# A change to a kernel

A Trainium2 kernel in Tile. Each change is traced through the code before it is run; then its result is given, and at the end why.

## The inputs

From the reference program:

~~~python
kernel_name = 'mk_xattn_ffn_d4_seqx_r4_9437e5'
~~~

The reference program's inputs, by name, type and shape:

~~~text
x: float32 [16, 256, 256]
ctx_1024: float32 [16, 256, 256]
mask_BxS2_ik0: int32 [16, 256]
L0_xattn_Wq: float32 [256, 256]
L0_xattn_Wk: float32 [256, 256]
L0_xattn_Wv: float32 [256, 256]
L0_ffn_Wg: float32 [8, 256]
L0_ffn_ln_scale: float32 [8, 256]
L0_ffn_ln_bias: float32 [8, 256]
L0_ffn_W1: float32 [8, 256, 64]
L0_ffn_b1: float32 [8, 64]
L0_ffn_W2: float32 [8, 64, 256]
L0_ffn_b2: float32 [8, 256]
L1_xattn_w_q: float32 [256, 256]
L1_xattn_w_kv: float32 [256, 512]
L1_xattn_w_proj: float32 [256, 256]
L1_xattn_b_proj: float32 [256]
L1_xattn_g_x: float32 [256]
L1_xattn_b_x: float32 [256]
L1_xattn_g_kv: float32 [256]
L1_xattn_b_kv: float32 [256]
L1_ffn_Wg: float32 [256, 16]
L1_ffn_W1: float32 [16, 256, 1024]
L1_ffn_A1: float32 [16, 256, 16]
L1_ffn_B1: float32 [16, 16, 1024]
L1_ffn_W2: float32 [16, 1024, 256]
L1_ffn_A2: float32 [16, 1024, 16]
L1_ffn_B2: float32 [16, 16, 256]
L2_xattn_Wq: float32 [256, 256]
L2_xattn_bq: float32 [256]
L2_xattn_Wk: float32 [256, 256]
L2_xattn_bk: float32 [256]
L2_xattn_Wv: float32 [256, 256]
L2_xattn_bv: float32 [256]
L2_xattn_Wo: float32 [256, 256]
L2_xattn_bo: float32 [256]
L2_ffn_ln1_w: float32 [256]
L2_ffn_c_attn_w: float32 [256, 768]
L2_ffn_c_proj_w: float32 [256, 256]
L2_ffn_ln2_w: float32 [256]
L2_ffn_router_w: float32 [256, 8]
L2_ffn_w1: float32 [256, 4096]
L2_ffn_w2: float32 [4096, 256]
L3_xattn_g1: float32 [256]
L3_xattn_b1: float32 [256]
L3_xattn_g2: float32 [256]
L3_xattn_b2: float32 [256]
L3_xattn_Wq: float32 [256, 512]
L3_xattn_Wkv: float32 [256, 1024]
L3_xattn_Wout: float32 [512, 256]
L3_xattn_bout: float32 [256]
L3_ffn_weight: float32 [256, 256]
L3_ffn_bias: float32 [256]
~~~

## The kernel

This version passes the check below. Parts that the changes do not touch are left out, as marked.

~~~python
from contextlib import ExitStack, contextmanager
import ml_dtypes
import numpy as np
import concourse.bass as bass
import concourse.tile as tile
from concourse import bass_isa, mybir
F32 = mybir.dt.float32
BF16 = mybir.dt.bfloat16
BF = ml_dtypes.bfloat16
I32 = mybir.dt.int32
U32 = mybir.dt.uint32
AF = mybir.ActivationFunctionType
# ... lines 13 to 16 left out
P = 128
B = 16
S = 256
D = 256
NI = S // P
NC = D // P
# ... lines 23 to 26 left out
CAUSAL_FILL = -1e30
FP8_MAX = 448.0
FAR = 2.0 ** 20
def bcast(ap, axis, n):
    ap = ap.unsqueeze(axis)
    shape = list(ap.shape)
    shape[axis] = n
    return ap.to_broadcast(shape)
FILL_ROW = 8
HN, HD = 8, 64
class Stack:
    def __init__(self, ctx, tc, aps):
        self.ctx, self.tc, self.nc, self.a = ctx, tc, tc.nc, aps
        pool = lambda name, bufs, **kw: ctx.enter_context(tc.tile_pool(name=name, bufs=bufs, **kw))
        self.keep = pool("keep", 1)
# ... lines 42 to 46 left out
        self.fetches, self.puts = [], []
    def name(self, what):
        self.uid += 1
        return f"{what}_{self.uid}"
    @contextmanager
    def psum(self, big, out, one):
        with ExitStack() as ctx:
            pool = lambda name, bufs: ctx.enter_context(
                self.tc.tile_pool(name=self.name(name), bufs=bufs, space=bass.MemoryType.PSUM)
            )
            self.ps_big, self.ps_o, self.ps_1 = pool("ps_big", big), pool("ps_o", out), pool("ps_1", one)
            yield
    def tile(self, pool, shape, tag, dtype=F32):
        return pool.tile(shape, dtype, tag=tag, name=self.name(tag))
    def constants(self):
        nc = self.nc
        self.ident = self.tile(self.keep, [P, P], "ident")
        nc.scalar.dma_start(self.ident, self.a["c_ident"])
        self.ones = self.tile(self.keep, [1, P], "ones")
        nc.vector.memset(self.ones, 1.0)
        self.mhalf = self.tile(self.keep, [P, NI], "mhalf")
# ... lines 68 to 74 stand in the diff
        self.sel_col = self.loaded("c_sel_col", [P, 2])
        self.vs = []
        for n in range(3):
            v = self.tile(self.keep, [P, NI, 16, 32], f"v{n}")
            nc.gpsimd.memset(v, 1.0)
            self.vs.append(v)
        self.negs = []
        for n in range(2):
            m = self.tile(self.keep, [P, NI, P], f"neg{n}", BF16)
            nc.vector.memset(m, 0.0)
            r = m.rearrange("p i (j r) -> p i j r", r=32)
            nc.vector.memset(r[:, :, :, FILL_ROW : FILL_ROW + 3], 1.0)
            self.negs.append(m)
        self.spot = self.tile(self.keep, [1, 1], "spot")
    def loaded(self, key, shape, dtype=F32):
        t = self.tile(self.keep, shape, key, dtype)
        self.nc.scalar.dma_start(t, self.a[key])
        return t
    def load_rows(self, first, behind):
        nc = self.nc
        for b in range(first, behind):
            t = self.tile(self.keep, [P, NI, D], f"x{b}")
            nc.sync.dma_start(t, self.a["x"][b].rearrange("(i p) d -> p i d", p=P))
            self.x.append(t)
    def context(self, pool, b):
        t = self.tile(pool, [P, NI, D], "ctx")
# ... lines 101 to 106 left out
    def row(self, pool, key, n=D):
# ... lines 108 to 110 left out
    def row_all(self, pool, key, n=D):
# ... lines 112 to 114 left out
    def matrix(self, pool, src, tag, n):
        t = self.tile(pool, [P, src.shape[0] // P, n], tag)
        self.nc.sync.dma_start(t, src.rearrange("(c p) n -> p c n", p=P))
        return t
    def mean_var(self, pool, src, tag):
        nc = self.nc
        st = self.tile(pool, [P, NI, nc.vector.BN_STATS_DIM], tag + "st")
        mv = self.tile(pool, [P, NI, nc.vector.BN_AGGR_DIM], tag + "mv")
        for i in range(NI):
            nc.vector.bn_stats(st[:, i, :], src[:, i, :])
            nc.vector.bn_aggr(mv[:, i, :], st[:, i, :])
        return mv
    def rstd(self, pool, mv, tag, twice=False):
# ... lines 128 to 130 left out
        if twice:
            nc.gpsimd.tensor_scalar(t, mv[:, :, 1], 1.0 + EPS, EPS * EPS, ALU.mult, ALU.add)
        else:
            nc.gpsimd.tensor_scalar(t, mv[:, :, 1], EPS, None, ALU.add)
        nc.gpsimd.tensor_tensor(r, t, self.mhalf, ALU.pow)
        return r
    def centred(self, pool, src, mv, r, tag):
        t = self.tile(pool, [P, NI, D], tag)
        for i in range(NI):
            self.nc.vector.tensor_scalar(
                t[:, i, :], src[:, i, :], mv[:, i, 0:1], r[:, i : i + 1], ALU.subtract, ALU.mult
            )
        return t
    def transposed(self, src, dst, scale=None, shift=None):
        nc = self.nc
        ps = self.tile(self.ps_1, [P, NC, S], "ps1")
        for c in range(NC):
            for i in range(NI):
                nc.tensor.transpose(
                    ps[:, c, i * P : (i + 1) * P], src[:, i, c * P : (c + 1) * P], self.ident
                )
        if scale is None:
            nc.scalar.copy(dst, ps)
            return
        for c in range(NC):
            nc.scalar.activation(
                dst[:, c, :], ps[:, c, :], AF.Identity,
                bias=0.0 if shift is None else shift[:, c : c + 1], scale=scale[:, c : c + 1],
            )
    def attention16(self, *, after=None, **how):
        nc, tc = self.nc, self.tc
        with ExitStack() as ctx:
            pool = lambda name, bufs: ctx.enter_context(
                tc.tile_pool(name=self.name(name), bufs=bufs, reuse_waits="tile")
            )
            self.att1, self.att, self.att3 = pool("a1", 1), pool("a2", 2), pool("a3", 3)
            self.pTs, self.att6 = pool("a4", 4), pool("a6", 6)
            ctx.enter_context(self.psum(2, 1, 3))
            own = how.get("own", False)
            with tc.manual_schedule(engines=ALL):
                work = [{"b": b} for b in range(B)]
                at = lambda b: work[b] if 0 <= b < B else None
                if not own:
                    for b in range(2):
                        work[b]["ctx"] = self.context(self.att, b)
                if self.ready:
                    self.ready.standing(self.att1)
                for it in range(-3, B + (2 if after else 1)):
                    if self.ready and 0 <= it + 4 < B:
                        self.fetches += self.ready.fetched(it + 4)
                    self.iteration(
                        at(it - 2), at(it - 1), at(it), at(it + 1), at(it + 2), at(it + 3), at(it + 4), after, how
                    )
                while self.puts:
                    self.puts.pop(0)()
        self.ready = None
    def iteration(self, wr, wo_, we, wm, wf, wn, wl, after, how):
        none = iter(())
        f = self.project(wf, **how) if wf else none
        n = self.norm(wn, **how) if wn else none
        r = wr["after"] if wr and after else none
        causal, masked = how.get("causal", False), how.get("masked", False)
        def step(*gs):
            for g in gs:
                next(g, None)
        for s in range(8):
            self.scores(we, wm, s, causal, masked, how["scale"])
# ... lines 198 to 249 stand in the diff
            if wm or wr:
                for jobs in [self.fetches or self.puts] + ([self.puts] if s in (1, 3) else []):
                    if jobs:
                        jobs.pop(0)()
        for go in self.fetches:
            go()
        self.fetches = []
    def norm(self, w, *, own=False, inner=False, q_twice=False, kv_norm=False, masked=False, o_add=None, **_):
        nc, two = self.nc, self.att
        b = w["b"]
        xs = self.x[b]
        if masked:
            w["raw"] = self.tile(self.att1, [P, S], "raw", I32)
            nc.sync.dma_start(w["raw"], self.a["mask_BxS2_ik0"][b].partition_broadcast(P))
        results = self.ready.combine(b) if self.ready else iter(())
        for _ in range(3):
            for _ in range(3):
                next(results, None)
            yield
        mv = self.mean_var(self.att6, xs, "x")
        r = self.rstd(two, mv, "x", q_twice)
        if inner:
            w["mv"], w["r"] = mv, self.rstd(self.att6, mv, "y")
        yield
        w["xn"] = self.centred(two, xs, mv, r, "xn")
        if o_add is not None:
            nc.gpsimd.tensor_tensor(xs, xs, bcast(o_add, 1, NI), ALU.add)
        cn = w.get("ctx")
        if kv_norm:
            cmv = self.mean_var(two, cn, "c")
            r = self.rstd(two, cmv, "c")
        yield
        if kv_norm:
            for i in range(NI):
                nc.vector.tensor_scalar(
                    cn[:, i, :], cn[:, i, :], cmv[:, i, 0:1], r[:, i : i + 1], ALU.subtract, ALU.mult
                )
        yield
    def project(self, w, *, wq, wk, wv, own=False, relu=False, q_scale=None, q_shift=None, kv_scale=None,
                kv_shift=None, q_add=None, k_add=None, v_add=None, masked=False, **_):
        nc, two, three = self.nc, self.att, self.att3
        b = w["b"]
        if masked:
# ... lines 293 to 298 stand in the diff
            self.transposed(w["ctx"], cT, kv_scale, kv_shift)
        yield
        q = self.tile(three, [P, 2, S], "q")
# ... lines 302 to 357 stand in the diff
        t, e, jj = s // 4, s // 2 % 2, s % 2
        rows = lambda j: slice(32 * j, 32 * j + (32 if e else 16))
        group = lambda j: slice(32 * j, 32 * j + 32)
        if we:
            pe = self.tile(self.ps_big, [P, 2, NI, S], "psb")
        if wm:
            pm = self.tile(self.ps_big, [P, 2, NI, S], "psb")
        for i in range(NI):
            at = slice(i * P, (i + 1) * P)
            for u in range(2):
                if we:
                    j = 2 * jj + u
                    q, k = we["q"][e], we["k"]
                    lo = i * P if causal else 0
                    nc.tensor.matmul(
                        pe[:, u, i, lo:S], k[rows(j), t, at], q[rows(j), t, lo:S], start=True, stop=False
                    )
                if wm:
                    j = 2 * (1 - jj) + u
                    q, k = wm["q"][e], wm["k"]
                    hi = (i + 1) * P if causal else S
                    nc.tensor.matmul(
                        pm[:, u, i, 0:hi], q[rows(j), t, at], k[rows(j), t, 0:hi], start=True,
                        stop=not (causal or masked),
                    )
                if we:
                    j = 2 * jj + u
                    sel = self.sel[:, e, :] if not masked else we["fill"][:, e, at]
                    nc.tensor.matmul(
                        pe[:, u, i, lo:S], sel[group(j)], we["negT"][t][group(j), lo:S], start=False, stop=True
                    )
                if wm and masked:
                    j = 2 * (1 - jj) + u
                    nc.tensor.matmul(
                        pm[:, u, i, :], self.fill_ones[group(j)], wm["fill"][group(j), 0, :],
# ... lines 393 to 400 stand in the diff
            if not causal:
                nc.scalar.activation(pT, pe, AF.Exp, scale=scale)
            else:
                for i in range(NI):
                    nc.scalar.activation(
                        pT[:, :, i, i * P : S], pe[:, :, i, i * P : S], AF.Exp, scale=scale
                    )
                    diag = pT[:, :, i, i * P : (i + 1) * P]
                    nc.gpsimd.affine_select(
                        out=diag, in_=diag, pattern=[[0, 2], [1, P]], base=0,
                        channel_multiplier=-1, compare_op=ALU.is_ge, fill=0.0,
                    )
        if wm:
            into = wm["max"][:, t, :, e, 2 * (1 - jj) : 2 * (1 - jj) + 2].rearrange("p i u -> p u i")
            if causal:
                for i in range(NI):
                    nc.vector.tensor_reduce(
                        into[:, :, i], pm[:, :, i, 0 : (i + 1) * P], AX.X, ALU.max, negate=True
                    )
            else:
                nc.vector.tensor_reduce(into, pm, AX.X, ALU.max, negate=True)
    def negated(self, w, t):
        nc = self.nc
        m = w["max"][:, t].rearrange("p i e j -> p i j e")
        rows = self.negs[t].rearrange("p i (j r) -> p i j r", r=32)
        left = m
        for n in range(3):
            into = rows[:, :, :, n : n + 6 : 3]
            nc.vector.tensor_copy(into, left)
            if n < 2:
                r = self.tile(self.att, [P, NI, 4, 2], "left")
                nc.vector.tensor_tensor(r, left, into, ALU.subtract)
                left = r
    def negated_turned(self, w, t):
        nc = self.nc
        ps = self.tile(self.ps_1, [P, S], "ps1", BF16)
        for i in range(NI):
            nc.tensor.transpose(ps[:, i * P : (i + 1) * P], self.negs[t][:, i, :], self.ident_b)
        negT = self.tile(self.att3, [P, S], f"negT{t}", BF16)
        nc.scalar.copy(negT, ps)
        w.setdefault("negT", {})[t] = negT
    def times_v(self, w, g, causal):
# ... lines 443 to 447 left out
        for i in range(NI):
            lo = i * P if causal else 0
# ... lines 450 to 455 left out
        if e == 1:
            uT = self.tile(self.att1, [P, 2, S], "uT")
            nc.scalar.copy(uT, po)
            w["uT", t] = uT
    def quotients(self, w, t):
        nc = self.nc
        if t == 0:
            w["o"] = self.tile(self.att1, [P, NI, D], "o")
        ps = self.tile(self.ps_1, [P, NI, 2, P], "ps1")
        for i in range(NI):
            for e in range(2):
                nc.tensor.transpose(ps[:, i, e, :], w["uT", t][:, e, i * P : (i + 1) * P], self.ident)
        ps = ps.rearrange("p i e (j r) -> p i (e j) r", r=32)
        inv = self.tile(self.small, [P, NI, 8], "inv")
        nc.vector.reciprocal(inv, ps[:, :, :, 16])
        o = w["o"].rearrange("p i (h d) -> p i h d", d=16)
        nc.vector.tensor_tensor(o[:, :, 8 * t : 8 * t + 8, :], ps[:, :, :, 0:16], bcast(inv, 3, 16), ALU.mult)
    def turned(self, w, *, wo=None, **_):
        if wo is None:
            self.nc.vector.tensor_tensor(self.x[w["b"]], self.x[w["b"]], w["o"], ALU.add)
            return
# ... lines 477 to 497 stand in the diff
        nc.gpsimd.tensor_copy(keep, raw)
        nc.gpsimd.tensor_scalar(keep, keep, 0.0, None, ALU.is_equal)
        fill = self.tile(self.att3, [P, 2, S], "fill", BF16)
        for e in range(2):
            nc.gpsimd.tensor_scalar(
                fill[:, e, :], keep, self.fill_col, self.sel_col[:, e : e + 1], ALU.mult, ALU.add
            )
        nc.gpsimd.tensor_scalar(keep, keep, -1.0, 1.0, ALU.mult, ALU.add)
        return keep, fill
    def weights16(self, name, out=True):
        keys = ("wq", "wk", "wv") + (("wo",) if out else ())
        return {k: self.matrix(self.aw, self.a[name + k], k, D) for k in keys}
    def attention64(self, *, after, **how):
        nc, tc = self.nc, self.tc
        with ExitStack() as ctx:
            pool = lambda name, bufs, **kw: ctx.enter_context(
                tc.tile_pool(name=self.name(name), bufs=bufs, reuse_waits="tile", **kw)
            )
            space = dict(space=bass.MemoryType.PSUM)
            self.att1, self.att, self.pTs = pool("a1", 1), pool("a2", 2), pool("a4", 4)
            self.ps_m, self.ps_t, self.ps_1 = pool("ps_m", 2, **space), pool("ps_t", 1, **space), pool("ps_1", 3, **space)
            self.left = iter(())
            with tc.manual_schedule(engines=ALL):
                work = [{"b": b, "P": {}, "PT": {}, "oT": None} for b in range(B)]
                at = lambda b: work[b] if 0 <= b < B else None
                for b in range(2):
                    work[b]["ctx"] = self.context(self.att, b)
                self.ready.standing(self.att1)
                for it in range(-2, B + 2):
                    if 0 <= it + 3 < B:
                        self.fetches += self.ready.fetched(it + 3)
                    self.turn64(at(it - 1), at(it), at(it + 1), at(it + 2), at(it + 3), after, how)
        self.ready = None
    def turn64(self, wo_, we, wf, wn, wl, after, how):
        none = iter(())
        f = self.project64(wf, **how) if wf else none
        n = self.norm64(wn, **how) if wn else none
        def step(*gs):
            for g in gs:
                next(g, None)
        for s in range(8):
            w, t = (wo_, s // 2 + 2) if s < 4 else (we, s // 2 - 2)
            if s % 2 == 0:
                if w:
# ... lines 542 to 555 stand in the diff
                    self.times_v64(w, t)
                if we:
                    self.exponentials64(we, 0)
                step(n)
                if wl and wl["b"] > 1:
                    wl["ctx"] = self.context(self.att, wl["b"])
            elif s == 2:
                step(f)
            elif s == 3:
                if we:
                    self.quotients64(we, 0)
                step(f)
                if w:
                    self.times_v64(w, t)
# ... lines 570 to 578 stand in the diff
                    self.times_v64(w, t)
                if wo_:
                    self.projected64(wo_, 0, **how)
                step(n)
            elif s == 6:
# ... lines 584 to 591 stand in the diff
                    self.times_v64(w, t)
                step(n, self.left)
                if we:
# ... lines 595 to 601 stand in the diff
        self.fetches = []
    def norm64(self, w, *, o_add, **_):
        nc, two = self.nc, self.att
        b = w["b"]
        xs, cn = self.x[b], w["ctx"]
        results = self.ready.combine(b)
        for _ in range(2):
            for _ in range(2):
                next(results, None)
            yield
        mv = self.mean_var(two, xs, "x")
        r = self.rstd(two, mv, "x", True)
        yield
        w["xn"] = self.centred(two, xs, mv, r, "xn")
        nc.gpsimd.tensor_tensor(xs, xs, bcast(o_add, 1, NI), ALU.add)
        cmv = self.mean_var(two, cn, "c")
        r = self.rstd(two, cmv, "c")
        yield
        for i in range(NI):
            nc.vector.tensor_scalar(
                cn[:, i, :], cn[:, i, :], cmv[:, i, 0:1], r[:, i : i + 1], ALU.subtract, ALU.mult
            )
        yield
    def project64(self, w, *, wq, wk, wv, scale, q_scale, q_shift, kv_scale, kv_shift, **_):
# ... lines 626 to 631 stand in the diff
            into = w[key] = self.tile(two, [P, 4, S], key)
            for t in range(0, 4, 2):
                ps = self.tile(self.ps_1, [P, 2, S], "ps1")
                for u in range(2):
                    for c in range(NC):
                        nc.tensor.matmul(
                            ps[:, u, :], m[:, c, (t + u) * P : (t + u + 1) * P], src[:, c, :],
                            start=c == 0, stop=c == NC - 1,
                        )
                if key == "q":
                    nc.scalar.mul(into[:, t : t + 2, :], ps, scale)
                else:
                    nc.scalar.copy(into[:, t : t + 2, :], ps)
                yield
        v = w["v"] = self.tile(two, [P, NI, HN * HD], "v")
        for i in range(NI):
            ps = self.tile(self.ps_1, [P, HN * HD], "ps1")
            for c in range(NC):
                nc.tensor.matmul(ps, cT[:, c, i * P : (i + 1) * P], wv[:, c, :], start=c == 0, stop=c == NC - 1)
            nc.scalar.copy(v[:, i, :], ps)
        w["sum"], w["neg"] = self.tile(two, [P, 4, 2, NI], "sum"), self.tile(two, [P, 4, 2, NI], "neg")
        yield
    def scores64(self, w, t):
        q, k = w["q"], w["k"]
        pm = w["pm"] = self.tile(self.ps_m, [P, 2, NI, S], "psm")
        for i in range(NI):
            for u in range(2):
                rows = slice(HD * u, HD * u + HD)
                self.nc.tensor.matmul(
                    pm[:, u, i, :], q[rows, t, i * P : (i + 1) * P], k[rows, t, :], start=True, stop=True
                )
    def largest64(self, w, t):
        self.nc.vector.tensor_reduce(w["neg"][:, t], w["pm"], AX.X, ALU.max, negate=True)
        w["pm", t] = w["pm"]
    def exponentials64(self, w, t):
        p, pm = self.tile(self.pTs, [P, 2, NI, S], "P"), w.pop(("pm", t))
        w["P"][t] = p
        for u in range(2):
            for i in range(NI):
                self.nc.scalar.activation(
                    p[:, u, i, :], pm[:, u, i, :], AF.Exp, bias=w["neg"][:, t, u, i : i + 1],
                    accum_out=w["sum"][:, t, u, i : i + 1],
                )
    def quotients64(self, w, t):
        nc = self.nc
        inv = self.tile(self.small, [P, 2, NI], "inv")
        nc.vector.reciprocal(inv, w["sum"][:, t])
        p = w["P"][t]
        nc.gpsimd.tensor_tensor(p, p, bcast(inv, 3, S), ALU.mult)
    def turned64(self, w, t, u):
        nc, p = self.nc, w["P"][t]
        if u == 0:
            w["PT"][t] = self.tile(self.att, [P, 2, NI, S], "PT")
        ps = self.tile(self.ps_t, [P, NI, S], "pst")
        for kt in range(NI):
            for i in range(NI):
                nc.tensor.transpose(ps[:, kt, i * P : (i + 1) * P], p[:, u, i, kt * P : (kt + 1) * P], self.ident)
        nc.vector.tensor_copy(w["PT"][t][:, u], ps)
    def times_v64(self, w, t):
        nc = self.nc
        pT = w["PT"].pop(t)
        if t == 0:
            w["oT"] = self.tile(self.att, [P, 4, S], "oT")
        po = self.tile(self.ps_1, [P, S], "ps1")
# ... lines 696 to 701 left out
        nc.scalar.copy(w["oT"][:, t, :], po)
    def projected64(self, w, i, *, wo, **_):
        nc, xs = self.nc, self.x[w["b"]][:, i, :]
        ps = self.tile(self.ps_1, [P, D], "ps1")
        for c in range(4):
            nc.tensor.matmul(ps, w["oT"][:, c, i * P : (i + 1) * P], wo[:, c, :], start=c == 0, stop=c == 3)
        nc.vector.tensor_tensor(xs, ps, xs, ALU.add)
    def weights64(self, pool):
        return {k: self.tile(pool, [P, 4 if k == "wo" else NC, D if k == "wo" else HN * HD], k) for k in ("wq", "wk", "wv", "wo")}
# ... lines 711 to 714 left out
    def layer0(self):
        nc, tc, a = self.nc, self.tc, self.a
        with ExitStack() as ctx:
            own = ctx.enter_context(tc.tile_pool(name="l0", bufs=1))
# ... lines 719 to 734 left out
                ps = self.tile(self.ps_1, [1, 512], "ps1")
# ... lines 736 to 742 left out
            def after(b, rows):
                mv = self.mean_var(self.att, rows, "i")
                rs = self.rstd(self.att, mv, "i", True)
                yield
                xn = self.centred(self.att, rows, mv, rs, "rn")
                yield
                yield from r.route(self.att, b, xn)
            with tc.tile_pool(name="l0w", bufs=1) as one:
# ... lines 751 to 756 left out
    def layer1(self):
        nc, tc, a = self.nc, self.tc, self.a
        with ExitStack() as ctx:
            own = ctx.enter_context(tc.tile_pool(name="l1", bufs=1))
# ... lines 761 to 769 left out
            def low_rank(e, half):
                at = slice(half * 512, half * 512 + 512)
                def first():
# ... lines 773 to 775 left out
                    for c in range(NC):
                        ps = self.tile(self.ps_1, [P, 512], "ps1")
                        nc.tensor.matmul(ps, a1[:, c * P : (c + 1) * P], b1, start=True, stop=True)
                        into = r.w1[:, e, c, at]
                        nc.vector.tensor_tensor(into, ps, into, ALU.add)
                def second():
# ... lines 782 to 784 left out
                    for f in range(0, 4, 2):
                        ps = self.tile(self.ps_1, [P, 2, D], "ps1")
                        for u in range(2):
                            nc.tensor.matmul(ps[:, u, :], a2[:, (f + u) * P : (f + u + 1) * P], b2, start=True, stop=True)
                        into = r.w2[:, e, 4 * half + f : 4 * half + f + 2, :]
                        nc.vector.tensor_tensor(into, ps, into, ALU.add)
                return first, second
            def after(b, rows):
                mv = self.mean_var(self.att, rows, "i")
                rs = self.rstd(self.att, mv, "i")
                yield
                xn = self.centred(self.att, rows, mv, rs, "rn")
                yield
                yield from r.route(self.att, b, xn)
            self.chores += [r.constants, *(load(e) for e in range(4))]
            self.chores += [go for e in range(4) for half in range(2) for go in low_rank(e, half)]
            self.attention16(
                scale=0.25, q_twice=True, q_scale=col("L1_gx"), q_shift=col("L1_bx"), kv_norm=True,
# ... lines 803 to 807 left out
    def layer2_attention(self):
        w = self.next_weights
        with self.tc.tile_pool(name="l2a", bufs=1) as own:
            self.attention16(
                scale=0.25, q_add=self.column(own, "L2_bq", 2), k_add=self.column(own, "L2_bk", 2),
                v_add=self.row_all(own, "L2_bv"), o_add=self.row_all(own, "L2_bo"), **w,
            )
    def layer2_ffn(self, loads):
        nc, tc, a = self.nc, self.tc, self.a
        with ExitStack() as ctx:
            own = ctx.enter_context(tc.tile_pool(name="l2", bufs=1))
# ... lines 819 to 823 left out
            def load(e):
                def go():
                    at = slice(e * 512, e * 512 + 512)
# ... lines 827 to 830 left out
            def after(b, rows):
                mv = self.mean_var(self.att, rows, "i")
                rs = self.rstd(self.att, mv, "i")
                yield
                xn = self.centred(self.att, rows, mv, rs, "rn")
                nc.gpsimd.tensor_tensor(self.x[b], self.x[b], rows, ALU.add)
                yield
                yield from r.route(self.att, b, xn)
# ... lines 839 to 842 left out
    def layer3_attention(self, w):
        nc, a = self.nc, self.a
        with self.tc.tile_pool(name="l3", bufs=1) as own:
            col = lambda key: self.column(own, key, 2)
            def after(b, rows):
                mv = self.mean_var(self.att, rows, "i")
                rs = self.rstd(self.att, mv, "i")
                yield
                xn = self.centred(self.att, rows, mv, rs, "rn")
                yield
                xnT = self.xnT[:, b]
                self.transposed(xn, xnT)
                yield
                nc.vector.tensor_reduce(
                    self.x_maxes[:, b : b + 1], xnT, AX.XY, ALU.max, apply_absolute_value=True
                )
                yield
            self.attention64(
                after=after, scale=0.125, q_scale=col("L3_g1"), q_shift=col("L3_b1"), kv_scale=col("L3_g2"),
# ... lines 862 to 885 left out
    def layer3(self, out, w):
        nc, tc = self.nc, self.tc
        with ExitStack() as ctx:
# ... lines 889 to 891 left out
            wt, bias = self.tile(one, [P, NC, D], "w"), self.tile(one, [P, D], "L3_bias")
            wq = self.tile(one, [P, NC, D], "wq8", BF16)
# ... lines 894 to 904 left out
            two = pool("q2", 2)
            ps_1 = ctx.enter_context(tc.tile_pool(name="psq", bufs=4, space=bass.MemoryType.PSUM))
# ... lines 907 to 926 left out
    def run(self, out):
# ... lines 928 to 934 left out
        with self.tc.tile_pool(name="l3w", bufs=1) as pool:
# ... lines 936 to 938 left out
class Routed:
    rows = B * S
    region = rows + P
    most = 132
    def __init__(self, stack, pool, *, e, k, run, hidden, gate, tag, scale=None):
        self.s, self.nc = stack, stack.nc
        self.e, self.k, self.run, self.hidden, self.scale = e, k, run, hidden, scale
# ... lines 946 to 948 left out
        self.tiles = self.rows * k * run // e // P + (run - 1 if self.by_choice else 0)
        self.all_tiles = self.tiles if self.by_choice else self.rows * min(k, run) // P + run - 1
        tile = lambda shape, name, dtype=F32: s.tile(pool, shape, name, dtype)
        keep = lambda shape, name, dtype=F32: s.tile(s.keep, shape, name + tag, dtype)
# ... lines 953 to 961 left out
        def load(key, shape, dtype=F32, part=None):
            t = self.c[key] = tile(shape, key, dtype)
            src = s.a[f"{key}_{tag}"] if f"{key}_{tag}" in s.a else s.a[key]
# ... lines 965 to 972 left out
        self.next = tile([P, run], "next")
# ... lines 974 to 980 left out
        self.group, self.scatters = "scatters" + tag, []
        self.bound = run * self.region - 1
    def constants(self):
        for t, src in self.todo:
            self.nc.sync.dma_start(t, src)
        self.nc.vector.tensor_copy(self.next, self.c["c_base"])
    def clear(self, pool):
        z = self.s.tile(pool, [P, 4, D], "zeros")
        into = self.s.results.rearrange("(p r) d -> p r d", p=P)
# ... lines 990 to 996 left out
    def route(self, pool, b, xn):
# ... lines 998 to 1000 left out
        xT = s.tile(s.att1, [P, NC, S], "rT")
        s.transposed(xn, xT, self.scale)
        yield
        lg = s.tile(s.ps_1, [P, NI, e], "ps1")
# ... lines 1005 to 1035 left out
        ps = s.tile(s.ps_1, [P, 3, run], "ps1")
# ... lines 1037 to 1086 left out
    def ends(self, pool):
# ... lines 1088 to 1090 left out
        rows, whole = tile([P, run], "rows"), tile([P, run], "whole", I32)
# ... lines 1092 to 1096 left out
        sums, end = tile([P, run, run], "sums"), tile([P, run], "end")
# ... lines 1098 to 1101 left out
        step = tile([P, run], "step")
# ... lines 1103 to 1109 left out
        expert, before, most = tile("expert"), tile("before"), tile("most")
# ... lines 1111 to 1125 left out
    def indices(self, pool, rows, n, end):
# ... lines 1127 to 1129 left out
        shift, edge, more = tile([P, run], "shift"), tile([P, run], "edge"), tile([P, run], "more")
# ... lines 1131 to 1153 left out
        at = tile(list(pos.shape), "at")
# ... lines 1155 to 1159 left out
    def experts(self, func):
# ... lines 1161 to 1169 left out
        with ExitStack() as ctx:
            pool = lambda name, bufs, **kw: ctx.enter_context(tc.tile_pool(name=s.name(name), bufs=bufs, **kw))
            one, two, four, eight = pool("r1", 1), pool("r2", 2), pool("r4", 4), pool("r8", 8)
            ps = pool("rps", 2, space=bass.MemoryType.PSUM)
            rows, n, end, last, step = self.ends(one)
# ... lines 1175 to 1177 left out
            both = s.tile(one, [P, 2], "both")
# ... lines 1179 to 1197 left out
            def registers(t):
                if t % 8 == 0:
                    at = slice(t, min(t + 8, P))
                    _, r = nc.values_load_multi_w_load_instructions(
# ... lines 1202 to 1204 left out
                    _, p = nc.values_load_multi_w_load_instructions(
# ... lines 1206 to 1216 left out
            def turned(x):
                pt = s.tile(ps, [P, NC, P], "psx")
                for c in range(NC):
                    nc.tensor.transpose(pt[:, c, :], x[:, c * P : (c + 1) * P], s.ident)
                xT = s.tile(four, [P, NC, P], "exT")
                if self.scale is None:
                    nc.vector.tensor_copy(xT, pt)
                else:
                    nc.vector.tensor_tensor(xT, pt, bcast(self.scale, 2, P), ALU.mult)
                return xT
# ... lines 1227 to 1260 left out
            def result(into, place, hT):
# ... lines 1262 to 1271 left out
                nc.scalar.dma_start(self.results[into, :], y)
            with tc.manual_schedule(engines={eng.PE}):
                ahead, many = 6, self.tiles
                x, xT, h = {}, {}, {}
# ... lines 1276 to 1278 left out
                for t in range(2):
                    xT[t] = turned(x.pop(t))
                h[0] = hiddens(places[0], xT.pop(0))
                for t in range(many):
# ... lines 1283 to 1286 left out
                    if t + 1 < many:
                        h[t + 1] = hiddens(places[t + 1], xT.pop(t + 1))
                    if t + 2 < many:
                        xT[t + 2] = turned(x.pop(t + 2))
# ... lines 1291 to 1295 left out
            with tc.If(more > many):
                left = self.all_tiles - many
                no = s.tile(one, [1, left], "no")
                nc.sync.dma_start(no, a["c_tile_no"][:, many : many + left])
                done = s.tile(one, [1, left, run], "rdone")
                nc.vector.tensor_tensor(done, bcast(no, 2, run), bcast(end[0:1], 1, left), ALU.is_ge)
                first, expert = self.table(one, "r", done, [1, left], no, n, last, step)
                late = s.tile(one, [1, 2, left], "late", I32)
                nc.vector.tensor_copy(late[:, 0, :], first)
                nc.vector.tensor_scalar(late[:, 1, :], expert, float(unit), None, ALU.mult)
                with tc.For_i(0, left, 1) as t:
                    start = nc.values_load(late[:, 0, bass.ds(t, 1)], engines=[eng.SP], max_val=far, **limits)
                    place = nc.values_load(late[:, 1, bass.ds(t, 1)], engines=[eng.PE], max_val=most, **limits)
                    hT = hiddens_turned(0, hiddens(place, turned(load(start))))
                    result(bass.ds((t + many) * P, P), place, hT)
            s.ready = self
    def standing(self, pool):
        self.turns = []
        for u in range(2):
            y = self.s.tile(pool, [P, NI, self.slots, D], f"fetched{u}")
# ... lines 1316 to 1328 left out
    def combine(self, b):
        nc, y, xs = self.nc, self.turns[b % 2], self.s.x[b]
        if self.k == 1:
            yield nc.vector.tensor_tensor(xs, y[:, :, 0, :], xs, ALU.add)
            return
        for i in range(NI):
            for j in range(self.slots):
                yield nc.vector.scalar_tensor_tensor(
                    xs[:, i, :], y[:, i, j, :], self.gates[:, NI * b + i, j : j + 1], xs[:, i, :],
                    ALU.mult, ALU.add,
                )
def split(w):
    w = w.reshape(*w.shape[:-1], 2, 2, 4, 16)
    return np.swapaxes(w, -3, -2).reshape(*w.shape[:-4], 256)
def columns(v):
    return np.ascontiguousarray(v.reshape(-1, P).T)
def laid_out(i):
    i = {k: np.asarray(v) for k, v in i.items()}
    a = {k: i[k] for k in ("x", "ctx_1024", "mask_BxS2_ik0")}
    place = np.arange(P) % 32
    a["c_ident"] = np.eye(P, dtype=np.float32)
    a["c_ident_b"] = a["c_ident"].astype(BF)
    a["c_odd"] = (place >= 16).astype(np.float32)[:, None]
    a["c_sel_col"] = np.stack([(place // 3 == e).astype(np.float32) for e in range(2)], 1)
    a["c_sel_max"] = np.repeat(a["c_sel_col"][:, :, None], P, 2).astype(BF)
    is_fill = (place >= FILL_ROW) & (place < FILL_ROW + 3)
    a["c_fill_ones"] = np.repeat(is_fill[:, None], P, 1).astype(BF)
    fill, col = 4.0 * MASK_FILL, np.zeros(P, np.float32)
    for n in range(3):
        part = float(np.float32(fill).astype(BF))
        col[place == FILL_ROW + n] = part
# ... lines 1360 to 1366 stand in the diff
        a[f"c_upto_{tag}"] = every(np.tril(np.ones((run, run))))
    a["c_before"] = np.triu(np.ones((P, P)), 1).astype(BF)
    a["c_ones_b"] = np.ones((P, P), BF)
    a["c_jk"] = every(np.arange(2))
    a["c_base"] = every(np.arange(8) * Routed.region)
    a["c_p"] = np.arange(P, dtype=np.float32)[:, None]
    a["c_tile_no"] = np.arange(Routed.most, dtype=np.float32)[None]
    a["L0_wq"], a["L0_wk"] = split(i["L0_xattn_Wq"].T), split(i["L0_xattn_Wk"].T)
    a["L0_wv"] = i["L0_xattn_Wv"].T
    a["L0_wg"], a["L0_ls"], a["L0_lb"] = i["L0_ffn_Wg"].T, i["L0_ffn_ln_scale"].T, i["L0_ffn_ln_bias"].T
    a["L0_w1"], a["L0_b1"] = i["L0_ffn_W1"], i["L0_ffn_b1"].reshape(1, 512)
    a["L0_w2"], a["L0_b2"] = i["L0_ffn_W2"], i["L0_ffn_b2"][None]
    a["L1_wq"], a["L1_wk"] = split(i["L1_xattn_w_q"]), split(i["L1_xattn_w_kv"][:, :D])
    a["L1_wv"], a["L1_wo"] = i["L1_xattn_w_kv"][:, D:], i["L1_xattn_w_proj"]
    a["L1_bo"] = i["L1_xattn_b_proj"]
    for k in ("g_x", "b_x", "g_kv", "b_kv"):
        a["L1_" + k.replace("_", "")] = columns(i["L1_xattn_" + k])
# ... lines 1384 to 1391 left out
    a["L2f_wq"], a["L2f_wk"], a["L2f_wv"] = split(qkv[:, :D]), split(qkv[:, D : 2 * D]), qkv[:, 2 * D :]
# ... lines 1393 to 1401 left out
    return {k: np.ascontiguousarray(v) for k, v in a.items()}
def kernel(**inputs):
# ... lines 1404 to 1411 left out
    out = nc.dram_tensor("out", (B, S, D), F32, kind="ExternalOutput").ap()
# ... lines 1413 to 1416 left out
~~~

## The check

Each version is built for the chip and then run in the instruction-level simulator with its race detector on. The run must end, and the outputs must be finite and agree with the reference within bounds. A version can fail by a data race, a semaphore race, a deadlock, NaN or inf, wrong values, a read of memory that it has not written, or a refusal by the build. The simulator fills memory that was never written with NaN and refuses most reads of bytes that still belong to an earlier tile. Tile gives a tile its slot at its first write; tiles of one tag take their slots in the order in which the code first writes them, while other ready work may be reordered; a deadlock over slots is found when the kernel is built.

## Change 1, to the kernel above

~~~diff
--- before.py
+++ after.py
@@ -68,7 +68,8 @@
         nc.gpsimd.memset(self.mhalf, -0.5)
         self.ident_b = self.loaded("c_ident_b", [P, P], BF16)
         self.sel = self.loaded("c_sel_max", [P, 2, P], BF16)
-        self.causal = self.loaded("c_causal", [P, P], BF16)
+        self.parts = self.loaded("c_parts", [P, 4, P], BF16)
+        self.causal = self.loaded("c_causal", [P, 4, P], BF16)
         self.fill_ones = self.loaded("c_fill_ones", [P, P], BF16)
         self.odd = self.loaded("c_odd", [P, 1])
         self.fill_col = self.loaded("c_fill_col", [P, 1])
@@ -198,52 +199,54 @@
             if s == 0:
                 if wo_:
                     self.times_v(wo_, 3, causal)
-                step(f)
-                step(r)
+                step(f, r, n)
+            elif s == 1:
+                step(f, r)
                 if we:
                     self.negated(we, 1)
-                step(n)
                 if wl and not how.get("own") and wl["b"] > 1:
                     wl["ctx"] = self.context(self.att, wl["b"])
-            elif s == 1:
-                if we:
-                    self.negated_turned(we, 1)
-                step(f)
-                step(r)
+                step(n)
             elif s == 2:
                 if we:
                     self.times_v(we, 0, causal)
                 if wo_:
                     self.quotients(wo_, 1)
-                step(r)
-                step(n)
+                step(f)
             elif s == 3:
-                step(f)
-                step(n)
+                if we:
+                    self.negated_turned(we, 1)
+                step(f, f, r, n)
             elif s == 4:
                 if we:
                     self.times_v(we, 1, causal)
-                if wo_:
-                    self.turned(wo_, **how)
-                step(r)
+                step(f)
                 if wm:
                     self.negated(wm, 0)
                 step(n)
             elif s == 5:
-                if wm:
-                    self.negated_turned(wm, 0)
-                step(f)
-                step(r)
+                if wo_:
+                    self.turned(wo_, **how)
+                step(f, r)
             elif s == 6:
                 if we:
                     self.times_v(we, 2, causal)
+                if wm:
+                    self.negated_turned(wm, 0)
+                if we:
                     self.quotients(we, 0)
-                if wo_ and how.get("inner"):
-                    wo_["inner"] = self.centred(self.att, self.x[wo_["b"]], wo_["mv"], wo_["r"], "inner")
-                step(n)
+                if wo_:
+                    if how.get("inner"):
+                        wo_["inner"] = self.centred(self.att, self.x[wo_["b"]], wo_["mv"], wo_["r"], "inner")
+                    self.projected(wo_, 0, **how)
+                step(r, n)
             else:
+                step(f)
                 if wo_:
-                    self.projected(wo_, after, **how)
+                    self.projected(wo_, 1, **how)
+                    if after is not None:
+                        wo_["after"] = after(wo_["b"], wo_.get("inner", self.x[wo_["b"]]))
+                        next(wo_["after"])
                 step(n)
                 for _ in range(min(3, len(self.chores))):
                     self.chores.pop(0)()
@@ -293,6 +296,7 @@
             keep, w["fill"] = self.key_mask(w["raw"])
         xT = self.tile(self.att1, [P, NC, S], "xT")
         self.transposed(w["xn"], xT, q_scale, q_shift)
+        yield
         cT = xT
         if not own:
             cT = self.tile(self.att1, [P, NC, S], "cT")
@@ -302,56 +306,51 @@
         qo = self.tile(three, [P, 2, S], "qo")
         k = self.tile(three, [P, 2, S], "k")
         w["q"], w["k"] = (q, qo), k
-        ps = self.channels(wq, xT)
-        if q_add is not None:
-            nc.vector.tensor_tensor(q, ps, bcast(q_add, 2, S), ALU.add)
-            nc.vector.tensor_scalar(qo, q, self.odd, None, ALU.mult)
-        elif relu:
-            nc.vector.tensor_scalar(q, ps, 0.0, None, ALU.max)
-            nc.vector.tensor_scalar(qo, ps, 0.0, self.odd, ALU.max, ALU.mult)
-        else:
-            nc.vector.tensor_copy(q, ps)
-            nc.scalar.activation(qo, ps, AF.Copy, scale=self.odd)
-        yield
-        ps = self.channels(wk, cT)
-        if masked:
-            nc.vector.tensor_tensor(k, ps, bcast(keep, 1, 2), ALU.mult)
-        elif relu:
-            nc.scalar.activation(k, ps, AF.Relu)
-        elif k_add is not None:
-            for t in range(2):
-                nc.scalar.activation(k[:, t, :], ps[:, t, :], AF.Identity, bias=k_add[:, t : t + 1])
-        else:
-            nc.scalar.copy(k, ps)
-        yield
-        ps = self.tile(self.ps_1, [P, NI, D], "ps1")
+        for t in range(2):
+            ps, into, odd = self.channels(wq, xT, t), q[:, t, :], qo[:, t, :]
+            if q_add is not None:
+                nc.vector.tensor_scalar(into, ps, q_add[:, t : t + 1], None, ALU.add)
+                nc.scalar.activation(odd, into, AF.Copy, scale=self.odd)
+            elif relu:
+                nc.vector.tensor_scalar(into, ps, 0.0, None, ALU.max)
+                nc.vector.tensor_scalar(odd, ps, 0.0, self.odd, ALU.max, ALU.mult)
+            else:
+                nc.vector.tensor_copy(into, ps)
+                nc.scalar.activation(odd, ps, AF.Copy, scale=self.odd)
+            yield
+        for t in range(2):
+            ps, into = self.channels(wk, cT, t), k[:, t, :]
+            if masked:
+                nc.vector.tensor_tensor(into, ps, keep, ALU.mult)
+            elif relu:
+                nc.scalar.activation(into, ps, AF.Relu)
+            elif k_add is not None:
+                nc.scalar.activation(into, ps, AF.Identity, bias=k_add[:, t : t + 1])
+            else:
+                nc.scalar.copy(into, ps)
+            yield
+        v = w["v"] = self.vs[b % 3]
+        w["max"] = self.tile(two, [P, 2, NI, 2, 4], "max")
         for i in range(NI):
+            ps = self.tile(self.ps_1, [P, D], "ps1")
             for c in range(NC):
                 nc.tensor.matmul(
-                    ps[:, i, :], cT[:, c, i * P : (i + 1) * P], wv[:, c, :], start=c == 0, stop=c == NC - 1
+                    ps, cT[:, c, i * P : (i + 1) * P], wv[:, c, :], start=c == 0, stop=c == NC - 1
                 )
-        v = self.vs[b % 3]
-        into = v[:, :, :, 0:16]
-        part = ps.rearrange("p i (h d) -> p i h d", h=16)
-        if relu:
-            nc.scalar.activation(into, part, AF.Relu)
-        elif v_add is not None:
-            for i in range(NI):
-                nc.vector.tensor_tensor(
-                    into[:, i], part[:, i], v_add.rearrange("p (h d) -> p h d", h=16), ALU.add
-                )
-        else:
-            nc.scalar.copy(into, part)
-        w["v"] = v
-        w["max"] = self.tile(two, [P, 2, NI, 2, 4], "max")
-        yield
-    def channels(self, w, src):
-        ps = self.tile(self.ps_1, [P, 2, S], "ps1")
-        for t in range(2):
-            for c in range(NC):
-                self.nc.tensor.matmul(
-                    ps[:, t, :], w[:, c, t * P : (t + 1) * P], src[:, c, :], start=c == 0, stop=c == NC - 1
-                )
+            into, part = v[:, i, :, 0:16], ps.rearrange("p (h d) -> p h d", h=16)
+            if relu:
+                nc.scalar.activation(into, part, AF.Relu)
+            elif v_add is not None:
+                nc.vector.tensor_tensor(into, part, v_add.rearrange("p (h d) -> p h d", h=16), ALU.add)
+            else:
+                nc.scalar.copy(into, part)
+            yield
+    def channels(self, w, src, t):
+        ps = self.tile(self.ps_1, [P, S], "ps1")
+        for c in range(NC):
+            self.nc.tensor.matmul(
+                ps, w[:, c, t * P : (t + 1) * P], src[:, c, :], start=c == 0, stop=c == NC - 1
+            )
         return ps
     def scores(self, we, wm, s, causal, masked, scale):
         nc = self.nc
@@ -393,8 +392,12 @@
                         start=False, stop=True,
                     )
             if wm and causal:
-                for u in range(2):
-                    nc.tensor.matmul(pm[:, u, i, at], self.ident_b, self.causal, start=False, stop=True)
+                for g in range(4):
+                    for u in range(2):
+                        rows_of = group(2 * (1 - jj) + u)
+                        nc.tensor.matmul(
+                            pm[:, u, i, at], self.parts[rows_of, g], self.causal[rows_of, g], start=False, stop=g == 3
+                        )
         if we:
             pT = self.tile(self.pTs, [P, 2, NI, S], "pT")
             we["pT", s] = pT
@@ -477,21 +480,16 @@
         oT = self.tile(self.att1, [P, NC, S], "oT")
         self.transposed(w["o"], oT)
         w["oT"] = oT
-    def projected(self, w, after, *, wo=None, **_):
-        nc = self.nc
-        rows = w.get("inner", self.x[w["b"]])
-        if wo is not None:
-            ps = self.tile(self.ps_1, [P, NI, D], "ps1")
-            for i in range(NI):
-                for c in range(NC):
-                    nc.tensor.matmul(
-                        ps[:, i, :], w["oT"][:, c, i * P : (i + 1) * P], wo[:, c, :],
-                        start=c == 0, stop=c == NC - 1,
-                    )
-            nc.vector.tensor_tensor(rows, ps, rows, ALU.add)
-        if after is not None:
-            w["after"] = after(w["b"], rows)
-            next(w["after"])
+    def projected(self, w, i, *, wo=None, **_):
+        if wo is None:
+            return
+        rows = w.get("inner", self.x[w["b"]])[:, i, :]
+        ps = self.tile(self.ps_1, [P, D], "ps1")
+        for c in range(NC):
+            self.nc.tensor.matmul(
+                ps, w["oT"][:, c, i * P : (i + 1) * P], wo[:, c, :], start=c == 0, stop=c == NC - 1
+            )
+        self.nc.vector.tensor_tensor(rows, ps, rows, ALU.add)
     def key_mask(self, raw):
         nc = self.nc
         keep = self.tile(self.att1, [P, S], "keep")
@@ -542,14 +540,10 @@
                     self.turned64(w, t, 0)
                 if we:
                     self.scores64(we, s // 2)
-                if w:
-                    self.turned64(w, t, 1)
-                if we:
-                    self.largest64(we, s // 2)
             elif we and s > 1:
                 self.exponentials64(we, s // 2)
             if s == 0:
-                step(n, self.left)
+                step(f)
             elif s == 1:
                 step(f)
                 if w:
@@ -570,9 +564,6 @@
                 step(self.left, n)
             elif s == 4:
                 step(f)
-                if we:
-                    self.quotients64(we, 1)
-                step(self.left)
             elif s == 5:
                 step(f)
                 if w:
@@ -584,8 +575,6 @@
                 if wo_:
                     self.projected64(wo_, 1, **how)
                     self.left = after(wo_["b"], self.x[wo_["b"]])
-                if we:
-                    self.quotients64(we, 2)
             else:
                 step(f)
                 if w:
@@ -595,7 +584,20 @@
                     self.quotients64(we, 3)
                 for _ in range(min(3, len(self.chores))):
                     self.chores.pop(0)()
-            if we and self.fetches and s % 2:
+            if s % 2 == 0:
+                if w:
+                    self.turned64(w, t, 1)
+                if we:
+                    self.largest64(we, s // 2)
+                if s == 0:
+                    step(n, self.left)
+                elif s == 4:
+                    if we:
+                        self.quotients64(we, 1)
+                    step(self.left)
+                elif s == 6 and we:
+                    self.quotients64(we, 2)
+            elif we and self.fetches:
                 self.fetches.pop(0)()
         for go in self.fetches:
             go()
@@ -626,6 +628,7 @@
         nc, two = self.nc, self.att
         xT, cT = self.tile(self.att1, [P, NC, S], "xT"), self.tile(self.att1, [P, NC, S], "cT")
         self.transposed(w["xn"], xT, q_scale, q_shift)
+        yield
         self.transposed(w["ctx"], cT, kv_scale, kv_shift)
         yield
         for key, m, src in (("q", wq, xT), ("k", wk, cT)):
@@ -1360,7 +1363,8 @@
         fill -= part
     a["c_fill_col"] = col[:, None]
     above = np.arange(P)[None, :] > np.arange(P)[:, None]
-    a["c_causal"] = np.where(above, CAUSAL_FILL, 0.0).astype(BF)
+    parts = lambda m: np.tile(m.reshape(4, 32, P).swapaxes(0, 1), (4, 1, 1)).astype(BF)
+    a["c_parts"], a["c_causal"] = parts(np.eye(P)), parts(np.where(above, CAUSAL_FILL, 0.0))
     every = lambda x: np.broadcast_to(np.asarray(x, np.float32), (P, *np.shape(x)))
     for tag, (e, k, run) in {"L0": (8, 1, 8), "L1": (16, 4, 4), "L2": (8, 2, 8)}.items():
         a[f"c_below_{tag}"] = every(np.tril(np.ones((run, e)), -1))
~~~

### Trace

1. The diff, in order.
 - Constants: new `c_parts` and a larger `c_causal`, both `[P, 4, P]` BF16 in `keep`.
 - `iteration`: moves steps of f, n and r, `negated`, `negated_turned`, `turned` and the context load, and splits `projected`.
 - `project`: extra yields, with each `ps1` tile halved to 256 columns.
 - `channels`: takes `t`.
 - `scores`: the causal add becomes eight K=32 matmuls per i.
 - `projected`: one i per call.
 - `turn64`: second `turned64`, `largest64` and quotients move later; one more f step.
 - `project64`: one more yield.
 - `laid_out`: builds both arrays.

2. Are `c_parts` and `c_causal` the right bytes? `m.reshape(4, 32, P).swapaxes(0, 1)` is [32,4,128]; `np.tile(..., (4,1,1))` is [128,4,128]. So row 32j+r, part g holds m[32g+r]. The sum over g and r of eye[32g+r,m]·C[32g+r,n] is C[m,n] for any j. The loads use the same keys and shapes. Growth in `keep` is 1024 + 768 = 1792 bytes per partition; the total cannot be formed, because pool lines are left out. The dram declarations in `kernel` are left out too.

3. Do the K=32 matmuls meet a PSUM rule? `pm[:, u]` spans NI·S·4 = 2048 bytes, one bank per u. The first write there is `q[rows(j), t, at]` with j = 2(1-jj)+u. The new ones use `group(2 * (1 - jj) + u)`, the same j. At jj=0, u=0 is row tile 2 and u=1 is row tile 3, in different banks. The Trainium skill's PSUM page forbids different row tiles writing one bank at once; here each bank sees only one row tile until it is evacuated. For i=1 the new start clears bits of i=0's columns, but i=0's four parts were issued before it, so its group is complete. The parts write `at`, inside 0:hi, with `start=False` onto bits that the opening matmul set. They add and do not overwrite.

4. Does project finish in its iteration? Yields are now xT, cT, q0, q1, k0, k1, v0, v1: eight. f steps: s0 1, s1 1, s2 1, s3 2, s4 1, s5 1, s7 1: eight. The last lands v1 at s7; the next trip takes the batch as wm, and v is first read later, as we. Norm has 3+1+1+1 = 6 yields; its steps are s0, s1, s3, s4, s6, s7: six. r had s0, s1, s2, s4, s5 and has s0, s1, s3, s5, s6: five both times. The body of `route` is partly left out, but its number of advances is unchanged.

5. Could the context load overwrite a live ctx? Tag `ctx` has 2 slots. At it=-2, wl is b=2 and wants the slot of b=0. f call 2 at s1 transposes ctx 0, and `wl["ctx"] = self.context(...)` comes after it in s1. Middle it=5: b=9 replaces b=7, read by call 2 at s1 first. At the end wl is None. The kv_norm write of cn in n's sixth call at s7 precedes the read at the next s1. This closes.

6. `raw` has one slot. In `step(f, r, n)` f runs `key_mask` on the old raw before n loads the new one. `keep` is read by calls 5 and 6, long before the next `key_mask`. `xT` with own is read until v1 at s7; its next write is the following s0.

7. Is negT ready? `scores` reads `negT[1]` from s=4; `negated(we, 1)` is at s1 and `negated_turned(we, 1)` at s3. Its max entries came from s4–7 of the previous trip. `negated(wm, 0)` at s4 follows scores 0–3, and the turn at s6 precedes the next s0. `max` has 2 slots: the tile for b+2 is made at s5 and first written next trip, while b's was last read at s1. `self.vs[b % 3]`: b+2 shares b-1's tile, whose last read is `times_v(wo_, 3)` at s0; the writes come at s5 and s7. No entry is lost.

8. Output side. `quotients(wo_, 1)` at s2 completes o; `turned` at s5 reads it; `quotients(we, 0)` at s6 makes the next o in the one slot. oT is written at s5 and read by `projected` 0 at s6 and 1 at s7. `inner` is made at s6 before `projected(wo_, 0)`, and `after` receives that tile or x once both halves are added. With six slots, the inner `mv` live from it-1 to it+3 needs five. With `wo` None, `projected` returns and x already has the add from s5.

9. Operands in project. `q_add[:, t : t + 1]` is a per-partition scalar for a Vector read of PSUM with an SBUF output; `odd` then goes through ScalarE from SBUF with `scale=self.odd`, which the other branch also used. Tile orders that cross-engine read. `keep` [P,256] matches the halved ps. `part` is [P,16,16], like `v[:, i, :, 0:16]`. Banks: psb 2·2, ps_o 1, ps1 3, total 8, unchanged. Every `ps1` is evacuated right after its matmuls in written order, so manual order cannot form a circular slot wait.

10. turn64. project64 yields xT, cT, q twice, k twice, v: seven. f steps are s0, s1, s2, s3, s4, s5, s7: seven. ctx b=it+1 is read at s1 before the load of b=it+3. `largest64` follows `scores64` within the same even s, and `exponentials64` pops ("pm", t) at the following odd s. Is P divided before it is turned? t=0 quotient s3, turn s4; t=1 quotient late in s4, turn s6; t=2 quotient s6, turn next s0; t=3 quotient s7, turn next s2. All hold. The two `turned64` halves both precede `times_v64` at the odd s. psm 2·2, pst 1, ps1 3 is again 8 banks. `left` still steps at s7, s0, s3, s4 for its four remaining advances.

11. Puts: r's later calls move by one s, while a put is popped most s values and the rest drain in the final `while self.puts`. How puts hold tiles is left out; two `rn` slots give more than a trip of room.

12. The riskiest new access is the row-tiled causal accumulation into `pm`; it is closed by `rows_of = group(2 * (1 - jj) + u)`, which matches the opening matmul's row tile. The generator counts balance at 8, 6, 5 and 7. No fault follows from the printed lines, so the forecast is a pass, with residual doubt on unseen space and route lines.

Verdict before the run: it passes the check (chance of passing: 85 in 100).

### Result

The version passed the check. It also gave the right result on a Trainium2 chip.

## Why change 1 passed

A near version failed with a data race:

~~~text
PsumBankConflict: PSUM bank conflict (core 0): PE WRITE(psb_4748_21144) and the earlier PE WRITE(psb_4748_21144) both use PSUM bank 0, partitions 0-31, and nothing orders them: the earlier instruction is PE instruction #12326 and engine PE is only synchronized with PE instructions through #12319. PSUM collision: two Tensor Engine matmuls from different row tiles (stationary operands at SBUF partitions 64 and 0, tiling mode 32x128) write the same PSUM bank quadrant (partitions 0-127 and 0-127) without ordering. The PE array runs different row tiles of one tiling mode concurrently; on trn2 this is NRT error 1004 (PSUM_COLLISION) at 4 or more fp32 columns per matmul and silently wrong sums at 1 [cut]
~~~

From that version to this one:

~~~diff
--- before.py
+++ after.py
@@ -69,5 +69,6 @@
         self.ident_b = self.loaded("c_ident_b", [P, P], BF16)
         self.sel = self.loaded("c_sel_max", [P, 2, P], BF16)
-        self.causal = self.loaded("c_causal", [P, P], BF16)
+        self.parts = self.loaded("c_parts", [P, 4, P], BF16)
+        self.causal = self.loaded("c_causal", [P, 4, P], BF16)
         self.fill_ones = self.loaded("c_fill_ones", [P, P], BF16)
         self.odd = self.loaded("c_odd", [P, 1])
@@ -394,6 +395,7 @@
                 for g in range(4):
                     for u in range(2):
+                        rows_of = group(2 * (1 - jj) + u)
                         nc.tensor.matmul(
-                            pm[:, u, i, at], self.ident_b[group(g)], self.causal[group(g)], start=False, stop=g == 3
+                            pm[:, u, i, at], self.parts[rows_of, g], self.causal[rows_of, g], start=False, stop=g == 3
                         )
         if we:
@@ -1362,5 +1364,6 @@
     a["c_fill_col"] = col[:, None]
     above = np.arange(P)[None, :] > np.arange(P)[:, None]
-    a["c_causal"] = np.where(above, CAUSAL_FILL, 0.0).astype(BF)
+    parts = lambda m: np.tile(m.reshape(4, 32, P).swapaxes(0, 1), (4, 1, 1)).astype(BF)
+    a["c_parts"], a["c_causal"] = parts(np.eye(P)), parts(np.where(above, CAUSAL_FILL, 0.0))
     every = lambda x: np.broadcast_to(np.asarray(x, np.float32), (P, *np.shape(x)))
     for tag, (e, k, run) in {"L0": (8, 1, 8), "L1": (16, 4, 4), "L2": (8, 2, 8)}.items():
~~~

The delicate place is the causal add in `scores`. The opening matmul into `pm[:, u]` takes its operands from `rows(j)` with `j = 2 * (1 - jj) + u`. The add is now four K=32 matmuls into that same bank, with nothing between them that waits.

The deciding rule is on the Trainium skill's PSUM page and in the message: two matmuls from different row tiles of one tiling mode must not write the same PSUM bank quadrant unordered.

`rows_of = group(2 * (1 - jj) + u)` gives all four parts the opening matmul's row tile. u=0 and u=1 have separate 2048-byte banks. The values hold because `parts` repeats every 32-row slice of the identity and the mask in all four partition groups, so the sum over g is still the mask.

The near version read `self.ident_b[group(g)]` and `self.causal[group(g)]`, so its row tile followed g. The message names stationary operands at partitions 64 and 0. That is likely the opening matmul at jj=0, u=0 (j=2) against g=0. The message does not name the source lines. The near version on a chip: not run. The message and the skill page agree on error 1004 and on silently wrong sums.

The trace in hindsight. Step 3 decided it: it took j=2 and j=3 at jj=0, gave each u its own bank, and matched the parts to the opening row tile. Step 2 supplied the value half: 32-row slices repeated four times, with 1024 + 768 = 1792 bytes of growth. Recounted, the advances are 8 for `project`, 6 for `norm`, 5 for r and 7 for `project64`, as stated. Steps 2, 4 and 11 leaned on left-out lines: the space total and dram declarations, the body of `route`, and how puts hold tiles. The pass settles the space and declarations for this build, and shows no fault from the moved `route` and put calls in the runs made.

To carry over. When a K=128 accumulating matmul is split into K=32 parts, check that every part writing a PSUM bank quadrant uses the same row tile as the matmul that opened the group, where the two are of one tiling mode and unordered, and that the constants hold the needed rows in that tile's partitions.
